# A change to a kernel

A Trainium2 kernel in raw Bass. Each change is traced through the code before it is run; then its result is given, and at the end why.

## The inputs

From the reference program:

~~~python
kernel_name = 'mk_adaln_ffn_d1_seqx_r2_5ca7ce'
_drawn_inputs = setup_inputs
def setup_inputs(seed: int=0):
    np.random.seed(seed)
    _w = jnp.asarray
    def _rec_inputs():
        import jax
        import jax.numpy as jnp
        _rk = jax.random.key(seed)
        x = -7.109e-05 + 0.9999 * jax.random.normal(jax.random.fold_in(_rk, 1), (32, 128, 2048), jnp.float32)
        _lenS = 128 - jax.random.randint(jax.random.fold_in(_rk, 7), (32,), 0, max(1, 128 // 4) + 1, jnp.int32)
        _lenS2 = 128 - jax.random.randint(jax.random.fold_in(_rk, 8), (32,), 0, max(1, 128 // 4) + 1, jnp.int32)
        itok_B_0_30 = jax.random.randint(jax.random.fold_in(_rk, 11), (32,), 0, 31, jnp.int32)
        return (x, itok_B_0_30)
    x, itok_B_0_30 = _rec_inputs()
    def _L0_cond_setup():
        import jax, jax.numpy as jnp
        import numpy as np
        B, C, D, T, S = (64, 128, 128, 2048, 32)
        key = jax.random.key(seed)
        k1, k2, k3 = jax.random.split(key, 3)
        x = jax.random.normal(k1, (B, C, T), dtype=jnp.float32)
        subjects = jax.random.randint(k2, (B,), 0, S, dtype=jnp.int64)
        weights = jax.random.normal(k3, (S, C, D), dtype=jnp.float32) * (1.0 / np.sqrt(C))
        return {'x': x, 'subjects': subjects, 'weights': weights}
    _L0_cond_all = _L0_cond_setup()
    _L0_cond_in = {k: v for k, v in _L0_cond_all.items() if k in ('weights',)}
    del _L0_cond_all
    def _L0_ffn_setup():
        import jax, jax.numpy as jnp
        import numpy as np
        BATCH, TOK, DIM, OUT = (4, 1024, 2048, 2048)
        E, R, TOP_K = (8, 16, 2)
        SCALING = 16.0 / R
        key = jax.random.key(seed)
        ks = jax.random.split(key, 6)
        return {'x': jax.random.normal(ks[0], (BATCH, TOK, DIM), dtype=jnp.float32), 'W_base': jax.random.normal(ks[1], (OUT, DIM), dtype=jnp.float32) / np.sqrt(DIM), 'b_base': jax.random.normal(ks[2], (OUT,), dtype=jnp.float32) * 0.01, 'W_gate': jax.random.normal(ks[3], (E, DIM), dtype=jnp.float32) * 0.01, 'A': jax.random.normal(ks[4], (E, R, DIM), dtype=jnp.float32) / np.sqrt(DIM), 'B': jax.random.normal(ks[5], (OUT, OUT // OUT * R * 0 + R), dtype=jnp.float32)[None].repeat(E, 0) * 0.0 + jax.random.normal(ks[5], (E, OUT, R), dtype=jnp.float32) * 0.02}
    _L0_ffn_all = _L0_ffn_setup()
    _L0_ffn_in = {k: v for k, v in _L0_ffn_all.items() if k in ('W_base', 'b_base', 'W_gate', 'A', 'B')}
    del _L0_ffn_all
    return {'x': x, 'itok_B_0_30': itok_B_0_30, 'L0_cond_weights': _L0_cond_in['weights'], 'L0_ffn_W_base': _L0_ffn_in['W_base'], 'L0_ffn_b_base': _L0_ffn_in['b_base'], 'L0_ffn_W_gate': _L0_ffn_in['W_gate'], 'L0_ffn_A': _L0_ffn_in['A'], 'L0_ffn_B': _L0_ffn_in['B']}
def setup_inputs(seed=0):
    import zlib
    import numpy as np
    out = dict(_drawn_inputs(seed))
    spreads = {}
    factors = {'L0_ffn_b_base': 8.0}
    for name, (base, spread) in spreads.items():
        noise = np.random.default_rng([zlib.crc32(name.encode()), seed]).standard_normal(out[name].shape)
        drawn = base * np.exp(spread * noise) if base else spread * noise
        out[name] = jnp.asarray(drawn.astype(out[name].dtype))
    for name, factor in factors.items():
        out[name] = (out[name] * factor).astype(out[name].dtype)
    return out
~~~

## The kernel

This version passes the check below. Parts that the changes do not touch are left out, as marked.

~~~python
from contextlib import ExitStack
import concourse.bass as bass
from concourse import mybir
P = 128
NB = 32
T = 2048
O = 2048
NP = NB // 2
KH = T // 2
C4 = 4
Q = C4 * P
NSTEP = 2 * NP
E, R = 8, 16
ER = E * R
HW = ER + E
NU = 8
# ... lines 17 to 32 left out
AX_X = mybir.AxisListType.X
NPROD = 7
A11, S1, A12, S2, A22, S4, S3 = range(NPROD)
B11, T1, B21, T2, T4, B22, T3 = range(NPROD)
U_A11, U_S1, U_A12, U_A22 = range(4)
SLOTS = 9
WHOLE = 3
NXR = 6
def adaln_ffn_kernel(nc, x, idx, w_cond, w_base, b_base, w_gate, a_lora, b_lora, out):
    part_dram = nc.dram_tensor("part_scratch", [NB, P, O], F32, kind="Internal").ap()
    h_dram = nc.dram_tensor("h_scratch", [NP, P, 2 * HW], F32, kind="Internal").ap()
    ft_dram = nc.dram_tensor("ft_scratch", [P, 3 * 2 * C4 * HW], F16, kind="Internal").ap()
    bt_dram = nc.dram_tensor("bt_scratch", [P, 2 * O], F16, kind="Internal").ap()
    wt_dram = nc.dram_tensor("wt_scratch", [NPROD, 2, P, 2, C4, Q], F16, kind="Internal").ap()
    inv_dram = nc.dram_tensor("inv_scratch", [P, O], BF16, kind="Internal").ap()
    with ExitStack() as ctx:
        def sb(name, shape, dt=F32):
            return ctx.enter_context(nc.sbuf_tensor(name, shape, dt))
        def bank(name):
            return ctx.enter_context(nc.psum_tensor(name, [P, Q], F32))
        def sem(name):
            return ctx.enter_context(nc.semaphore(name))
        TT = sb("TT", [P, NPROD, 2, 2, C4, Q], F16)
        FT = sb("FT", [P, 3, 2, C4 * HW], F16)
        BT = sb("BT", [P, 2, O], F16)
# ... lines 58 to 63 stand in the diff
        AF = sb("a_full", [P, 4, Q])
        SO = sb("s_parts", [P, SLOTS, 2, C4, P], F16)
        XR = sb("x_res", [P, NXR, Q])
        PC = sb("p_copies", [P, 3, Q])
        TM = sb("t_sums", [P, 2, Q])
# ... lines 69 to 75 left out
        pieces = late_words[:, 0:1344].bitcast(F16).rearrange("p (i q n) -> p i q n", i=NPIECE, q=NPROD)
# ... lines 77 to 93 left out
        y_inv = sb("y_inv", [P, 2, 2])
# ... lines 95 to 123 left out
        BX = [bank("bank_x0"), bank("bank_x1")]
        BY = [bank("bank_y0"), bank("bank_y1")]
        BZ = bank("bank_z")
        BD = bank("bank_d")
        BC = bank("bank_c")
        BH = bank("bank_h")
        def bank_of(g, i):
            if g == NU // 2:
                return (BX[1], BD)[i % 2]
            if g > NU // 2:
                return (BX[1], BD, BZ, BY[0])[i]
            return (BX[0], BX[1], BY[0], BY[1])[i]
# ... lines 136 to 189 left out
        xr_in = [sem(f"xr{i}_in") for i in range(NXR)]
        xr_out = [sem(f"xr{i}_out") for i in range(NXR)]
# ... lines 192 to 206 left out
        t_in = [[sem(f"t{i}_{q}_in") for q in range(NPROD)] for i in range(2)]
# ... lines 208 to 212 left out
        dve_chain = sem("dve_chain")
# ... lines 214 to 220 left out
        xp_lo = sem("xp_lo")
# ... lines 222 to 226 left out
        prod_done = sem("prod_done")
        p_copied = sem("p_copied")
        t_done = sem("t_done")
        r_ready = sem("r_ready")
        r_added = sem("r_added")
# ... lines 232 to 241 left out
        d_added = sem("d_added")
        last_added = sem("last_added")
# ... lines 244 to 275 left out
        def pair(n):
            return n % NP, n // NP
        def quads(t):
            return t.rearrange("p (c n) -> p c n", c=C4)
        def t_dst(q, u, part):
            s, r = u // 4, u % 4
# ... lines 282 to 295 stand in the diff
            return C4 * g + c + 1
        def piece(g, c, part):
            return (2 * (C4 * g + c) + part) % NPIECE
        def piece_turn(g, c, part):
            return 16 * ((2 * (C4 * g + c) + part) // NPIECE + 1)
        def xr_slot(m):
# ... lines 302 to 309 stand in the diff
        block = ctx.enter_context(nc.Block())
        @block.sync
        def _(sp):
            def load_x(n):
                p, k = pair(n)
                sp.dma_start(X[:, :, :], x[2 * p:2 * p + 2, :, k * KH:(k + 1) * KH].rearrange("b p t -> p b t")
# ... lines 316 to 321 left out
            def load_rows(g):
                k, u = g // NU, g % NU
                s, r = u // 4, u % 4
                for i in range(2):
                    o = s * KH + i * Q + r * P
                    at = (2 * g + i) % 4 + 4 * (g // (NU // 2))
                    sp.dma_start(rows_of(g, i), w_base[o:o + P, k * KH:(k + 1) * KH]).then_inc(stage_in[at], 16)
            def load_rows_ahead(g, chunks):
                s, r = g // 4, g % 4
                for i in range(2):
                    o = s * KH + i * Q + r * P
# ... lines 333 to 337 left out
            def store_piece(g, c, part):
                s, r = g // 4, g % 4
                sp.wait_ge((bg_hi, bg_lo)[part], n_chunk(g, c))
                at = piece(g, c, part)
                sp.dma_start(wt_dram[:, s, :, part, c, r * P:(r + 1) * P].rearrange("q p n -> p q n"), pieces[:, at, :, :]
                             ).then_inc(bg_out[at], 16)
            def store_inv(g):
                s, r = g // 4, g % 4
                sp.wait_ge(bg_inv, g + 1)
                sp.dma_start(inv_dram[:, s * KH:(s + 1) * KH].rearrange("p (i n) -> p i n", i=2)[:, :, r * P:(r + 1) * P],
                             inv_piece.rearrange("p (i n) -> p i n", i=2)).then_inc(bg_inv_out, 16)
# ... lines 349 to 370 stand in the diff
            sp.wait_ge(idx_in, 16)
            load_x(0)
            sp.dma_start(b_staged.rearrange("p (e n) -> p e n", e=E), b_rows).then_inc(b_in, 16)
            load_rows(1)
# ... lines 375 to 379 left out
            sp.wait_ge(xp_lo, 2)
# ... lines 381 to 387 left out
            sp.wait_ge(s_lo, NPROD)
# ... lines 389 to 407 left out
            for m in range(3):
                sp.wait_ge(xr_out[xr_slot(m)], xr_turn(m))
                load_tile(m + NXR)
            sp.wait_ge(xp_lo, 4)
            load_x(2)
            for n in range(NSTEP):
                p, k = pair(n)
# ... lines 415 to 423 left out
                for j in range(4 if n == 0 else 0, 8):
# ... lines 425 to 428 left out
                    if n == NP - 1 and j == 0:
                        sp.wait_ge(bg_out[H0_PIECE], piece_turn(NU - 1, C4 - 2, 1))
# ... lines 431 to 437 left out
                    if j == 0:
# ... lines 439 to 441 left out
                        if n + 2 < NSTEP:
                            sp.wait_ge(xp_lo, 2 * (n + 2))
                            load_x(n + 2)
                        if k == 1 and n + 1 < NSTEP:
# ... lines 446 to 452 left out
                    if m > 0 and m - 1 + NXR < 8 * NSTEP:
                        last = m - 1
                        sp.wait_ge(xr_out[xr_slot(last)], xr_turn(last))
                        load_tile(last + NXR)
# ... lines 457 to 461 left out
                        load_inv(0)
                    if n == NP - 1 and j == 6:
                        sp.wait_ge(bt_out, 16)
                        sp.dma_start(BT[:, :, :].rearrange("p s o -> p (s o)"), bt_dram).then_inc(bt_in, 16)
# ... lines 466 to 472 stand in the diff
            def link(ins):
                links[0] += 1
                ins.then_inc(pool_chain, 1)
                pool.wait_ge(pool_chain, links[0])
# ... lines 477 to 483 left out
            def w_lower(g):
                u = g % NU
                for i, q in enumerate((T1, T3, T2, T4)):
                    pool.wait_ge(w_sum_hi, 4 * g + i + 1)
# ... lines 488 to 494 stand in the diff
                chunk = full[c % 2].rearrange("p (i n) -> p i n", i=8)
                pool.wait_ge(bg_copied, n_chunk(g, c))
                nc.gpsimd.tensor_tensor(chunk[:, 5, :], chunk[:, 2, :], chunk[:, 0, :], ALU.subtract)
                link(nc.gpsimd.tensor_tensor(chunk[:, 4, :], chunk[:, 0, :], chunk[:, 1, :], ALU.subtract))
                link(nc.gpsimd.tensor_tensor(chunk[:, 6, :], chunk[:, 2, :], chunk[:, 4, :], ALU.subtract))
                nc.gpsimd.tensor_tensor(chunk[:, 7, :], chunk[:, 6, :], chunk[:, 3, :], ALU.subtract).then_inc(bg_sum, 1)
            def split_f_lo(k, dst):
                pool.wait_ge(f_hi, k + 1)
                nc.gpsimd.tensor_tensor(dst[:, 0:2, 1, :].rearrange("p f (c n) -> p f c n", n=HW),
                                        F12[k].rearrange("p (f c) n -> p f c n", f=2),
                                        dst[:, 0:2, 0, :].rearrange("p f (c n) -> p f c n", n=HW), ALU.subtract)
                nc.gpsimd.tensor_tensor(dst[:, 2, 1, :].rearrange("p (c n) -> p c n", n=HW), F21[k],
                                        dst[:, 2, 0, :].rearrange("p (c n) -> p c n", n=HW),
                                        ALU.subtract).then_inc(f_lo, 1)
            def add_r(m):
                n, j = m // 8, m % 8
                if n >= NP:
                    if j >= 4:
                        pool.wait_ge(d_added, 8 * (n - NP) + j + 1)
                    else:
                        pool.wait_ge(xr_in[xr_slot(m)], xr_turn(m))
                pool.wait_ge(r_ready, m + 1)
                nc.gpsimd.tensor_tensor(XR[:, xr_slot(m), :], XR[:, xr_slot(m), :], TM[:, m % 2, :],
                                        ALU.add).then_inc(r_added, 1)
            pool.wait_ge(b_in, 16)
            for k in range(4):
                part = nc.gpsimd.tensor_copy(
                    b_columns[:, k * Q:(k + 1) * Q].rearrange("p (j e r) -> p e j r", j=NJ // 4, e=E),
                    b_staged.rearrange("p (e j r) -> p e j r", e=E, j=NJ)[:, :, k * (NJ // 4):(k + 1) * (NJ // 4), :])
            part.then_inc(b_reordered, 1)
# ... lines 525 to 528 left out
            for k in range(2):
                ins = nc.gpsimd.tensor_tensor(F21[k], F12[k][:, C4:2 * C4, :], F12[k][:, 0:C4, :], ALU.subtract)
# ... lines 531 to 546 left out
            for n in range(NSTEP):
# ... lines 548 to 559 left out
                else:
                    for j in range(8 if n < NSTEP - 1 else 7):
                        add_r(8 * n + j)
        @block.scalar
        def _(act):
            def split_x_hi(n, i):
# ... lines 566 to 574 left out
                nc.scalar.activation(XP[:, 0, i, :], X[:, i, :], ACT.Copy, scale=xw_scale[:, i:i + 1])
                nc.scalar.activation(WCP[:, 0, i, :], WC[:, i, :], ACT.Copy,
                                     scale=xw_scale[:, 2 + i:3 + i]).then_inc(xp_hi, 1)
            def copy_a(n, u):
                act.wait_ge(cond_done, 4 * n + u + 1)
                if n > 0 and u == 0:
                    act.wait_ge(s_lo, NPROD * n)
# ... lines 582 to 586 left out
                nc.scalar.activation(AF[:, u, :], BC[:, :], ACT.Copy, scale=Y_DOWN).then_inc(af_copied, 1)
            af_of = {A11: 0, S1: 1, A12: 2, S2: 0, A22: 3, S4: 2, S3: 1}
            def s_upper(n, q):
                m = NPROD * n + q
                if n == 1 and q == S1:
                    act.wait_ge(w_sum_lo, 4 * (NU - 1) + 1)
                if m >= SLOTS:
                    before = m - SLOTS
                    act.wait_ge(prod_done, n_prod(before // NPROD, 1, before % NPROD))
                if q == S2:
                    act.wait_ge(s_sums, 3 * n + 1)
                elif q == S4:
                    act.wait_ge(s_sums, 3 * n + 2)
                elif q == S3:
# ... lines 601 to 603 left out
                nc.scalar.activation(SO[:, slot(n, q), 0, :, :], quads(AF[:, af_of[q], :]), ACT.Copy).then_inc(s_hi, 1)
            def copy_p(n, s, i):
                par = n % 2
                src, q, at, row = ((BX[s], 0, 0, 0), (BY[1], 1, 1, 1), (BX[s], 3, 0, 0), (BZ, 4, 2, 1))[i]
                act.wait_ge(prod_done, n_prod(n, s, q))
# ... lines 609 to 621 stand in the diff
                for i in range(2):
                    at = (2 * g + i) % 4 + 4 * (g // (NU // 2))
                    act.wait_ge(stage_in[at], 16 * (g % (NU // 2) // 2 + 1))
                    junk_at = ((B22, B11) if g >= NU // 2 else (B11, T1))[i]
                    ins = nc.scalar.activation(TT[:, junk_at, u // 4, :, :, u % 4 * P:(u % 4 + 1) * P],
                                               rows_of(g, i).rearrange("p (a c n) -> p a c n", a=2, c=C4), ACT.Abs,
                                               accum_out=row_sum[:, g % 2, i:i + 1])
                ins.then_inc(w_sums, 1)
            def w_upper_first(g):
# ... lines 631 to 633 left out
                nc.scalar.copy(inv_w[:, s * KH:(s + 1) * KH].rearrange("p (i n) -> p i n", i=2)[:, :, r * P:(r + 1) * P],
# ... lines 635 to 638 left out
                nc.scalar.activation(c12_of(g), bank_of(g, 0)[:, :], ACT.Copy).then_inc(w_first, 1)
                upper(g, 1, B11)
            def upper(g, i, q):
                act.wait_ge(w_tr, 4 * g + i + 1)
                nc.scalar.activation(t_dst(q, g % NU, 0), quads(bank_of(g, i)[:, :]), ACT.Copy).then_inc(w_first, 1)
            def w_upper_rest(g):
                upper(g, 2, B22)
                upper(g, 3, B21)
                for i, q in enumerate((T1, T3, T2, T4)):
                    act.wait_ge(w_sum, 4 * g + i + 1)
                    if g == NU // 2:
                        if q in (T1, T3):
                            act.wait_ge(f_lo, i + 1)
                        elif q == T2:
# ... lines 653 to 655 left out
                    nc.scalar.activation(t_dst(q, g % NU, 0), quads(t_full(g, q)), ACT.Copy).then_inc(w_sum_hi, 1)
# ... lines 657 to 659 left out
            def sum_rows_ahead(g):
                if g == 0:
                    act.wait_ge(w_sum_lo, 4 * NU)
                if g > 0:
                    for part in range(2):
                        act.wait_ge(bg_out[piece(g - 1, C4 - 1, part)], piece_turn(g - 1, C4 - 1, part))
                    act.wait_ge(bg_out[piece(g - 1, C4 - 2, 1)], piece_turn(g - 1, C4 - 2, 1))
# ... lines 667 to 671 left out
            def scale_rows_ahead(g, chunks):
                act.wait_ge(bg_scaled, g + 1)
                for i in range(2):
                    act.wait_ge(bg_rows[i], 16 * n_window(g, chunks[0]))
                    rows = halves(xp_rows[:, i, :], chunks)
                    ins = nc.scalar.activation(rows, rows, ACT.Copy, scale=row_scale[:, i:i + 1])
# ... lines 678 to 683 left out
            def copy_chunk(g, c):
# ... lines 685 to 687 left out
                else:
                    act.wait_ge(s_lo, NPROD * (n_window(g, c) + 1))
                nc.scalar.activation(full[c % 2][:, 0:Q], BD[:, :], ACT.Copy).then_inc(bg_copied, 1)
            def upper_chunk(g, c):
# ... lines 692 to 696 left out
                at = piece(g, c, 0)
                if piece_turn(g, c, 0) > 16:
                    act.wait_ge(bg_out[at], piece_turn(g, c, 0) - 16)
                nc.scalar.activation(pieces[:, at, :, :], full[c % 2][:, P:8 * P].rearrange("p (q n) -> p q n", q=NPROD),
                                     ACT.Copy).then_inc(bg_hi, 1)
            def load_weights(s, q):
                act.wait_ge(prod_done, n_prod(NP - 1, s, q))
                if s == 1 and q == 0:
                    for part in range(2):
                        act.wait_ge(bg_out[piece(NU - 1, C4 - 1, part)], piece_turn(NU - 1, C4 - 1, part))
                    act.wait_ge(bg_out[piece(NU - 1, C4 - 2, 1)], piece_turn(NU - 1, C4 - 2, 1))
                act.dma_start(TT[:, q, s, :, :, :], wt_dram[SAVED.index(q), s, :, :, :, :]).then_inc(t_in[s][q], 16)
# ... lines 709 to 712 left out
            def split_f_hi(k, dst):
                nc.scalar.activation(dst[:, 0:2, 0, :].rearrange("p f (c n) -> p f c n", n=HW),
                                     F12[k].rearrange("p (f c) n -> p f c n", f=2), ACT.Copy)
                nc.scalar.activation(dst[:, 2, 0, :].rearrange("p (c n) -> p c n", n=HW), F21[k],
                                     ACT.Copy).then_inc(f_hi, 1)
            def copy_features(j):
                act.wait_ge(a_tr, j + 1)
                nc.scalar.activation(F12[j // 2][:, j % 2 * C4:(j % 2 + 1) * C4, 0:ER], quads(BZ[:, :]),
                                     ACT.Copy).then_inc(a_copied, 1)
# ... lines 722 to 752 left out
            for k in range(2):
                nc.scalar.activation(F12[k][:, :, ER:HW],
                                     BC[:, k * 8 * E:(k + 1) * 8 * E].rearrange("p (c n) -> p c n", c=8),
                                     ACT.Copy).then_inc(f_full, 1)
# ... lines 757 to 760 left out
            nc.scalar.activation(BT_first[:, 0:O], b_transposed, ACT.Copy, scale=b_scale[:, 0:1]).then_inc(b_hi, 1)
# ... lines 762 to 794 left out
            for n in range(1, NSTEP):
                more = n + 1 < NSTEP
# ... lines 797 to 826 left out
                if n >= NP:
                    act.wait_ge(hwT_filled, n - NP + 1)
                    nc.scalar.activation(hwT[:, 0, :], BD[:, 0:2 * P], ACT.Copy).then_inc(hwT_hi, 1)
# ... lines 830 to 858 left out
                else:
# ... lines 860 to 863 left out
                    if more:
# ... lines 865 to 867 left out
                    copy_p(n, 1, U2_COPY)
                    if more:
# ... lines 870 to 874 left out
                elif chunks:
                    scale_rows_ahead(g, chunks)
                copy_p(n, 1, P4_COPY)
# ... lines 878 to 883 left out
        def _(dve):
            links = [0]
            def link(ins):
                links[0] += 1
                ins.then_inc(dve_chain, 1)
                dve.wait_ge(dve_chain, links[0])
            def power_of_two(dst, src, clamp):
                link(nc.vector.tensor_scalar(clamp, src, TINY, None, ALU.max))
                link(nc.vector.tensor_scalar(dst.bitcast(U32), clamp.bitcast(U32), EXP_MASK, None, ALU.bitwise_and))
            def find_maxima(n):
# ... lines 894 to 896 left out
                nc.vector.tensor_reduce(amax[:, 0:2], X[:, :, :], AX_X, ALU.max, apply_absolute_value=True)
# ... lines 898 to 900 left out
            def find_top(n):
# ... lines 902 to 906 left out
                nc.vector.tensor_scalar(top_diag[:, :], ident[0:4, 0:4], top_pow2[:, :], None,
                                        ALU.mult).then_inc(amax_top_ready, 1)
            def scale_x(n):
# ... lines 910 to 912 left out
                nc.vector.tensor_scalar(xw_scale[:, :], rpow2[:, :], TOP_X, None, ALU.mult).then_inc(x_scaled, 1)
                nc.vector.tensor_tensor(X[:, 1, 0:Q], X[:, 1, 0:Q], X[:, 1, Q:KH], ALU.add).then_inc(xs_added, 1)
                link(nc.vector.scalar_tensor_tensor(out=y_inv[:, n % 2, :], in0=pow2[:, 0:2], scalar=Y_UNIT,
                                                    in1=pow2[:, 2:4], op0=ALU.mult, op1=ALU.mult))
            def split_x_lo(n, i):
                dve.wait_ge(xp_hi, 2 * n + i + 1)
                nc.vector.scalar_tensor_tensor(out=XP[:, 1, i, :], in0=X[:, i, :], scalar=xw_scale[:, i:i + 1],
                                               in1=XP[:, 0, i, :], op0=ALU.mult, op1=ALU.subtract)
                nc.vector.scalar_tensor_tensor(out=WCP[:, 1, i, :], in0=WC[:, i, :], scalar=xw_scale[:, 2 + i:3 + i],
                                               in1=WCP[:, 0, i, :], op0=ALU.mult, op1=ALU.subtract).then_inc(xp_lo, 1)
            af_of = {A11: 0, S1: 1, A12: 2, S2: 0, A22: 3, S4: 2, S3: 1}
            def s_lower(n, q):
                dve.wait_ge(s_hi, n_s(n, q))
                nc.vector.tensor_tensor(SO[:, slot(n, q), 1, :, :], quads(AF[:, af_of[q], :]), SO[:, slot(n, q), 0, :, :],
# ... lines 927 to 930 left out
            def sum_s4_s3(n):
                dve.wait_ge(s_sums, 3 * n + 1)
                dve.wait_ge(s_lo, n_s(n, A12))
                nc.vector.tensor_tensor(AF[:, 2, :], AF[:, 2, :], AF[:, 0, :], ALU.subtract).then_inc(s_sums, 1)
# ... lines 935 to 944 stand in the diff
                dve.wait_ge(p_copied, n_copy(n, s, copy))
                if m >= 2:
                    dve.wait_ge(r_added, m - 1)
                nc.vector.scalar_tensor_tensor(out=TM[:, m % 2, :], in0=src[:, :],
# ... lines 949 to 961 stand in the diff
                if 0 < n <= NP:
                    dve.wait_ge(h_out, 16 * n)
                for i in range(2):
                    ins = nc.vector.scalar_tensor_tensor(out=h[:, i, :], in0=BH[:, i * HW:(i + 1) * HW],
                                                         scalar=y_inv[:, n % 2, i:i + 1], in1=inv_ag[:, :],
                                                         op0=ALU.mult, op1=ALU.mult)
                if n < NP:
                    ins.then_inc(h_ready, 1)
                else:
                    link(ins)
                    dve.wait_ge(h_in, 16 * (n - NP + 1))
                    ins = nc.vector.tensor_tensor(h[:, :, :], h[:, :, :], h0[:, :, :], ALU.add)
# ... lines 974 to 977 left out
            def route_tokens(n):
# ... lines 979 to 982 left out
                link(nc.vector.scalar_tensor_tensor(out=found[:, :, :], in0=shifted[:, :, :], scalar=0.0,
                                                    in1=iota_m8[:, :, :], op0=ALU.is_equal, op1=ALU.mult))
                link(nc.vector.tensor_reduce(first[:, :, :], found[:, :, :], AX_X, ALU.min))
                link(nc.vector.tensor_tensor(pick1[:, :, :], iota_m8[:, :, :], wide(first), ALU.is_equal))
                link(nc.vector.scalar_tensor_tensor(out=rest[:, :, :], in0=pick1[:, :, :], scalar=-1e38,
                                                    in1=shifted[:, :, :], op0=ALU.mult, op1=ALU.add))
                link(nc.vector.tensor_reduce(rest_max[:, :, :], rest[:, :, :], AX_X, ALU.max))
                link(nc.vector.tensor_tensor(found[:, :, :], rest[:, :, :], wide(rest_max), ALU.is_equal))
                link(nc.vector.tensor_tensor(found[:, :, :], found[:, :, :], iota_m8[:, :, :], ALU.mult))
                link(nc.vector.tensor_reduce(first[:, :, :], found[:, :, :], AX_X, ALU.min))
                link(nc.vector.tensor_tensor(pick2[:, :, :], iota_m8[:, :, :], wide(first), ALU.is_equal))
                link(nc.vector.tensor_tensor(pick2[:, :, :], pick1[:, :, :], pick2[:, :, :], ALU.add))
                dve.wait_ge(exps_ready, n - NP + 1)
                link(nc.vector.tensor_reduce(exp_sum[:, :, :], exps[:, :, :], AX_X, ALU.add))
                link(nc.vector.reciprocal(rtop[:, :, :], exp_sum[:, :, :]))
                link(nc.vector.tensor_tensor(top_p[:, :, :], exps[:, :, :], wide(rtop), ALU.mult))
                link(nc.vector.tensor_tensor(top_p[:, :, :], top_p[:, :, :], pick2[:, :, :], ALU.mult))
                link(nc.vector.tensor_reduce(top_sum[:, :, :], top_p[:, :, :], AX_X, ALU.add))
                link(nc.vector.reciprocal(rtop[:, :, :], top_sum[:, :, :]))
                link(nc.vector.scalar_tensor_tensor(out=route[:, :, :], in0=top_p[:, :, :], scalar=SCALING,
                                                    in1=wide(rtop), op0=ALU.mult, op1=ALU.mult))
            def weigh_features(n):
                if n > NP:
                    dve.wait_ge(hwT_filled, n - NP)
                for i in range(2):
                    ins = nc.vector.tensor_tensor(
                        hw[:, i, :].rearrange("p (e r) -> p e r", e=E),
                        h[:, i, 0:ER].rearrange("p (e r) -> p e r", e=E),
                        route[:, i, :].rearrange("p (e a) -> p e a", a=1).to_broadcast([P, E, R]), ALU.mult)
                link(ins)
                link(nc.vector.tensor_tensor(hw[:, :, :], hw[:, :, :],
                                             inv_b[:, :].rearrange("p (a n) -> p a n", a=1).to_broadcast([P, 2, P]),
                                             ALU.mult))
# ... lines 1016 to 1018 left out
                if n > NP:
                    dve.wait_ge(d_added, 8 * (n - NP))
                link(nc.vector.tensor_scalar(hw_inv[:, :], hw_pow2[:, :, 0], 1.0 / TOP, None, ALU.mult))
                nc.vector.scalar_tensor_tensor(out=hw[:, :, :], in0=hw[:, :, :], scalar=TOP,
                                               in1=hw_rpow2[:, :, :].to_broadcast([P, 2, P]),
                                               op0=ALU.mult, op1=ALU.mult).then_inc(hw_ready, 1)
            def split_hwT_lo(n):
                dve.wait_ge(hwT_hi, n - NP + 1)
                nc.vector.scalar_tensor_tensor(out=hwT[:, 1, :], in0=BD[:, 0:2 * P], scalar=1.0, in1=hwT[:, 0, :],
                                               op0=ALU.mult, op1=ALU.subtract).then_inc(hwT_ready, 1)
            def add_delta(n, j):
                m = 8 * n + j
                dve.wait_ge(delta_done, 8 * (n - NP) + j + 1)
                if j < 4:
# ... lines 1033 to 1039 stand in the diff
            def w_scales(g):
                dve.wait_ge(w_sums, g + 1)
                power_of_two(row_pow2[:, :], row_sum[:, g % 2, :], row_clamped[:, :])
                link(nc.vector.reciprocal(row_rpow2[:, :], row_pow2[:, :]))
                if g > 1:
# ... lines 1045 to 1047 left out
                for i in range(2):
                    nc.vector.tensor_scalar(diag[g % 2][:, i, :], ident[:, :], row_rpow2[:, i:i + 1], TOP_W,
                                            ALU.mult, ALU.mult)
                    ins = nc.vector.tensor_scalar(diag_inv[:, i, :], ident[:, :], row_pow2[:, i:i + 1], 1.0 / TOP_W,
                                                  ALU.mult, ALU.mult)
                ins.then_inc(w_diag, 1)
            def lower(g, q, src):
                nc.vector.scalar_tensor_tensor(out=t_dst(q, g, 1), in0=quads(src[:, :]), scalar=1.0,
                                               in1=t_dst(q, g, 0), op0=ALU.mult, op1=ALU.subtract).then_inc(w_lo, 1)
# ... lines 1057 to 1083 left out
            def scales_ahead(g):
# ... lines 1085 to 1090 left out
                nc.vector.tensor_scalar(row_scale[:, :], row_rpow2[:, :], TOP_W, None, ALU.mult).then_inc(bg_scaled, 1)
                for i in range(2):
                    ins = nc.vector.tensor_scalar(diag_inv[:, i, :], ident[:, :], row_pow2[:, i:i + 1], 1.0 / TOP_W,
                                                  ALU.mult, ALU.mult)
# ... lines 1095 to 1103 left out
            def lower_chunk(g, c):
# ... lines 1105 to 1107 left out
                at = piece(g, c, 1)
                if piece_turn(g, c, 1) > 16:
                    dve.wait_ge(bg_out[at], piece_turn(g, c, 1) - 16)
                nc.vector.tensor_tensor(pieces[:, at, :, :], full[c % 2][:, P:8 * P].rearrange("p (q n) -> p q n", q=NPROD),
# ... lines 1112 to 1133 left out
            nc.vector.tensor_scalar(agb_diag_inv[:, 0:P], ident[:, :], agb_pow2[:, :], 1.0 / TOP_A,
                                    ALU.mult, ALU.mult).then_inc(agb_diag, 1)
            dve.wait_ge(agb_diag, 1)
            agb_scales(1, E)
            nc.vector.tensor_scalar(agb_diag_inv[0:E, P:P + E], ident[0:E, 0:E], agb_pow2[0:E, :], 1.0 / TOP_A,
                                    ALU.mult, ALU.mult).then_inc(agb_diag, 1)
            nc.vector.tensor_scalar(g_staged, g_staged, agb_rpow2[0:E, :], TOP_A,
                                    ALU.mult, ALU.mult).then_inc(g_scaled, 1)
# ... lines 1142 to 1154 left out
            nc.vector.tensor_scalar(agb_diag_inv[:, 0:P], ident[:, :], agb_pow2[:, :], 1.0 / TOP,
                                    ALU.mult, ALU.mult).then_inc(agb_diag, 1)
# ... lines 1157 to 1164 left out
            nc.vector.scalar_tensor_tensor(out=BT_first[:, O:2 * O], in0=b_transposed, scalar=b_scale[:, :],
                                           in1=BT_first[:, 0:O], op0=ALU.mult, op1=ALU.subtract).then_inc(b_lo, 1)
# ... lines 1167 to 1196 left out
            finish(0, 1, C12)
# ... lines 1198 to 1201 left out
            finish(0, 1, C21)
            finish(0, 1, C22)
            for n in range(1, NSTEP):
                more, second = n + 1 < NSTEP, n >= NP
# ... lines 1206 to 1213 left out
                if n > NP and more:
                    find_top(n + 1)
                if second:
# ... lines 1217 to 1220 left out
                finish(n, 0, C11)
                if more:
# ... lines 1223 to 1225 left out
                if second:
                    split_hwT_lo(n)
                if more:
# ... lines 1229 to 1234 left out
                finish(n, 0, C12)
                if whole:
                    lower_chunk(g, chunks[3])
                if second:
                    add_delta(n, 0)
                finish(n, 0, C21)
                finish(n, 0, C22)
                if second and more:
                    s_lower(n + 1, A11)
                if second:
                    add_delta(n, 1)
                if not second:
# ... lines 1247 to 1250 left out
                    finish(n, 1, C11)
# ... lines 1252 to 1255 left out
                    s_lower(n + 1, S3)
                else:
                    if more:
                        s_lower(n + 1, S1)
                        sum_s2(n + 1)
# ... lines 1261 to 1267 stand in the diff
                        sum_s4_s3(n + 1)
                        s_lower(n + 1, A22)
                    add_delta(n, 4)
                    if more:
                        s_lower(n + 1, S4)
# ... lines 1273 to 1276 left out
                if n + 2 < NSTEP:
                    find_maxima(n + 2)
                finish(n, 1, C12)
                if second:
                    add_delta(n, 6)
# ... lines 1282 to 1287 stand in the diff
                nc.tensor.matmul(dst, lhs[0], rhs[0], start=start, stop=False, skip_group_check=chained)
                nc.tensor.matmul(dst, lhs[0], rhs[1], start=False, stop=False, skip_group_check=chained)
                return nc.tensor.matmul(dst, lhs[1], rhs[0], start=False, stop=stop, skip_group_check=chained)
            def spread(g):
# ... lines 1292 to 1294 left out
                for i in range(2):
                    mm = nc.tensor.matmul(BH[:, i * P:(i + 1) * P], ones[:, :], diag_inv[:, i, :], start=True, stop=True)
                mm.then_inc(w_spread, 1)
            def w_quad(g, i):
# ... lines 1299 to 1306 left out
                elif g == late_unit and i == 1:
                    pe.wait_ge(agb_inv, 2)
                elif g == late_unit and i >= 2:
                    consumed(g, i - 2)
                elif g == late_unit + 1 and i < 2:
                    consumed(g - 1, i + 2)
                elif g == late_unit + 1 and i == 2:
                    pe.wait_ge(p_copied, n_copy(0, 0, P4_COPY))
                elif g == late_unit + 1 and i == 3:
                    pe.wait_ge(t_done, n_tile(0, 0, C11))
                block_of, half = ((1, 0), (0, 0), (1, 1), (0, 1))[i]
                rows = rows_of(g, block_of)
                for c in range(C4):
                    mm = nc.tensor.matmul(bank_of(g, i)[:, c * P:(c + 1) * P],
                                          rows[:, half * Q + c * P:half * Q + (c + 1) * P],
                                          diag[g % 2][:, block_of, :], start=True, stop=True)
                mm.then_inc(w_tr, 1)
# ... lines 1324 to 1327 left out
            def cond(n, u):
                i, half = ((0, 0), (1, 0), (0, 1), (1, 1))[u]
                pe.wait_ge(xp_lo, 2 * n + 1 + i)
                if n > 0 or u > 0:
                    pe.wait_ge(af_copied, 4 * n + u)
                for c in range(C4):
                    ts = slice(half * Q + c * P, half * Q + (c + 1) * P)
                    mm = three(BC[:, c * P:(c + 1) * P], [XP[:, s, i, ts] for s in range(2)],
                               [WCP[:, s, i, :] for s in range(2)], True, True)
                mm.then_inc(cond_done, 1)
            def product(n, s, q):
# ... lines 1339 to 1341 left out
                if n == 0:
# ... lines 1343 to 1345 left out
                    elif q == 1:
                        pe.wait_ge(w_lo, 3 * unit + 3)
                        pe.wait_ge(w_sum_lo, 4 * unit + 1)
                    elif q == 3:
                        pe.wait_ge(w_sum_lo, 4 * unit + 3)
                    elif q == 4:
# ... lines 1352 to 1354 left out
                if q == 0 and n > 0:
                    pe.wait_ge(t_done, n_tile(n - 1, s, C22))
                elif q == 1 and before >= 0:
                    pe.wait_ge(t_done, n_tile(before // 2, before % 2, C12))
                elif q == 2 and before >= 0:
                    pe.wait_ge(t_done, n_tile(before // 2, before % 2, C11))
                elif q == 3:
                    pe.wait_ge(p_copied, n_copy(n, s, P1_COPY))
                elif q == 4 and before >= 0:
                    pe.wait_ge(p_copied, n_copy(before // 2, before % 2, P4_COPY))
                elif q == 5:
                    pe.wait_ge(p_copied, n_copy(n, s, P5_COPY))
                elif q == 6:
# ... lines 1368 to 1373 stand in the diff
                               opens and c == 0, c == C4 - 1, q not in (2, 4))
                mm.then_inc(prod_done, 1)
            def cond_after(n):
                if n < NP:
                    return {(0, 5): U_A11, (0, 6): U_S1, (1, 0): U_A12, (1, 1): U_A22}
# ... lines 1379 to 1388 left out
            def make_features(n):
# ... lines 1390 to 1394 left out
                if n > NP:
                    pe.wait_ge(d_added, 8 * (n - NP))
                for i, terms in enumerate((((A11, 0), (A12, 1)), ((S1, 0), (A22, 2)))):
                    for t, (q, f) in enumerate(terms):
                        for c in range(C4):
                            mm = three(BH[:, i * HW:(i + 1) * HW], [SO[:, slot(n, q), part, c, :] for part in range(2)],
                                       [FT[:, f, part, c * HW:(c + 1) * HW] for part in range(2)],
                                       t == c == 0, t == 1 and c == C4 - 1)
                mm.then_inc(h_done, 1)
            def spread_ahead(g):
                pe.wait_ge(bg_diag, g + 1)
                for i in range(2):
                    mm = nc.tensor.matmul(BD[:, i * P:(i + 1) * P], ones[:, :], diag_inv[:, i, :], start=True, stop=True)
                mm.then_inc(bg_spread, 1)
            def turn_chunk(g, c):
# ... lines 1410 to 1414 left out
                for i, (block_of, half) in enumerate(((1, 0), (0, 0), (1, 1), (0, 1))):
                    mm = nc.tensor.transpose(BD[:, i * P:(i + 1) * P],
                                             xp_rows[:, block_of, half * Q + c * P:half * Q + (c + 1) * P], ident[:, :])
                mm.then_inc(bg_tr, 1)
            def transpose_hw(n):
                pe.wait_ge(hw_ready, n - NP + 1)
                if n > NP:
                    pe.wait_ge(d_added, 8 * (n - NP))
                for i in range(2):
# ... lines 1424 to 1430 stand in the diff
                        pe.wait_ge(bt_in, 16)
                elif j == 1:
                    pe.wait_ge(h_ready, n + 1)
                else:
                    pe.wait_ge(d_added, 8 * (n - NP) + j - 1)
                three((BD, BH)[j % 2][:, :], [hwT[:, part, i * P:(i + 1) * P] for part in range(2)],
                      [BT[:, part, o:o + Q] for part in range(2)], True, True).then_inc(delta_done, 1)
            pe.wait_ge(consts, E + 2)
            def transpose_a(j):
                if j > 0:
                    pe.wait_ge(a_copied, j)
                for c in range(C4):
                    ts = slice(j * Q + c * P, j * Q + (c + 1) * P)
                    mm = nc.tensor.matmul(BZ[:, c * P:(c + 1) * P], a_staged[:, ts], agb_diag_f, start=True, stop=True)
                mm.then_inc(a_tr, 1)
            def transpose_b(j):
# ... lines 1447 to 1450 left out
                for c in range(C4):
                    mm = nc.tensor.transpose(BD[:, c * P:(c + 1) * P],
                                             b_columns[:, (C4 * j + c) * P:(C4 * j + c + 1) * P], ident[:, :])
                mm.then_inc(b_tr, 1)
# ... lines 1455 to 1481 left out
            for c in range(16):
                mm = nc.tensor.transpose(BC[:, c * E:(c + 1) * E], g_staged[:, c * P:(c + 1) * P], ident[0:E, 0:E])
            mm.then_inc(g_tr, 1)
# ... lines 1485 to 1516 left out
            for q in range(NPROD):
# ... lines 1518 to 1521 left out
            for n in range(1, NSTEP):
                more, second = n + 1 < NSTEP, n >= NP
# ... lines 1524 to 1529 left out
                if more:
# ... lines 1531 to 1533 left out
                for q in range(1, NPROD):
# ... lines 1535 to 1537 left out
                    if q == 2 and more:
                        spread_maxima(n + 1)
                    if q == 4 and second:
                        transpose_hw(n)
                    if more and (0, q) in cond_after(n):
# ... lines 1543 to 1555 stand in the diff
_INS = ['x', 'itok_B_0_30', 'L0_cond_weights', 'L0_ffn_W_base', 'L0_ffn_b_base', 'L0_ffn_W_gate', 'L0_ffn_A',
        'L0_ffn_B']
_OUTS = [((NB, P, O), 'float32')]
def kernel(**inputs):
    import numpy as _np
# ... lines 1561 to 1569 left out
    for i, (shape, dtype) in enumerate(_OUTS):
# ... lines 1571 to 1576 left out
~~~

## The check

Each version is built for the chip and then run in the instruction-level simulator with its race detector on. The run must end, and the outputs must be finite and agree with the reference within bounds. A version can fail by a data race, a semaphore race, a deadlock, NaN or inf, wrong values, a read of memory that it has not written, or a refusal by the build. The simulator fills memory that was never written with NaN and refuses most reads of bytes that still belong to an earlier tile. The race detector takes semaphore waits and drains, with what follows from them, as order. Queue order serves between TensorE's matmuls and transposes, except in the row-tile case below; on another engine it does not order a compute instruction's write after an earlier compute instruction's read, whatever the distance. It also counts as data races, when nothing orders them, two engines on one PSUM bank and 32-partition quadrant, reads included; two matmuls from different row tiles of one tiling mode into one bank and quadrant; and two Pool instructions in which different Q7 cores both read or both write the same 16 partitions, the cores being counted from each operand's start partition. A wait on an engine's compute instruction covers its earlier compute instructions. Most reads of SBUF or PSUM bytes last written under another tensor's name are refused, padding included.

## Change 1, to the kernel above

~~~diff
--- before.py
+++ after.py
@@ -58,6 +58,7 @@
         bias = BT[:, :, :].rearrange("p s o -> p (s o)").bitcast(F32)
         inv_w = sb("inv_w", [P, O], BF16)
         X = sb("x", [P, 2, KH])
+        last_p1 = X[:, 0, 0:Q]
         XP = sb("x_parts", [P, 2, 2, KH], F16)
         WC = sb("w_cond", [P, 2, P])
         WCP = sb("w_cond_parts", [P, 2, 2, P], F16)
@@ -282,14 +283,19 @@
             return TT[:, q, s, part, :, r * P:(r + 1) * P]
         def slot(n, q):
             return (NPROD * n + q) % SLOTS
+        LAST_PRODUCTS = (0, 1, 3, 4, 5, 6, 2)
+        LAST_TILES = (1, 2, 3, 0)
+        def is_last(n, s):
+            return n == NSTEP - 1 and s == 1
         def n_prod(n, s, q):
-            return 2 * NPROD * n + NPROD * s + q + 1
+            at = LAST_PRODUCTS.index(q) if is_last(n, s) else q
+            return 2 * NPROD * n + NPROD * s + at + 1
         P1_COPY, P5_COPY, U2_COPY, P4_COPY = range(4)
         def n_copy(n, s, i):
             return 4 * (2 * n + s) + i + 1
         C11, C12, C21, C22 = range(4)
         def n_tile(n, s, c):
-            return 4 * (2 * n + s) + c + 1
+            return 4 * (2 * n + s) + (LAST_TILES.index(c) if is_last(n, s) else c) + 1
         def n_s(n, q):
             return NPROD * n + q + 1
         def n_chunk(g, c):
@@ -302,8 +308,10 @@
             return m % NXR
         def xr_turn(m):
             return 16 * (m // NXR + 1)
-        def tile_of(j):
-            s, c = j // 4, j % 4
+        def tile_of(m):
+            s, c = m % 8 // 4, m % 4
+            if is_last(m // 8, s):
+                c = LAST_TILES[c]
             return c // 2, s * KH + (c % 2) * Q
         H0_PIECE = piece(NU - 1, C4 - 2, 1)
         assert H0_PIECE == 1
@@ -349,22 +357,26 @@
             def load_inv(s):
                 sp.dma_start(inv_w[:, s * KH:(s + 1) * KH], inv_dram[:, s * KH:(s + 1) * KH]).then_inc(inv_in[s], 16)
             def load_tile(m):
-                n, j = m // 8, m % 8
-                p, k = pair(n)
-                i, o = tile_of(j)
+                p, k = pair(m // 8)
+                i, o = tile_of(m)
                 src = x if k == 0 else part_dram
                 sp.dma_start(XR[:, xr_slot(m), :], src[2 * p + i, :, o:o + Q]).then_inc(xr_in[xr_slot(m)], 16)
             def store_tile(m):
                 n, j = m // 8, m % 8
                 p, k = pair(n)
-                i, o = tile_of(j)
+                i, o = tile_of(m)
                 if k == 1 and j < 4:
                     sp.wait_ge(d_added, 8 * (n - NP) + j + 1)
                 elif m < 8 * NSTEP - 1:
                     sp.wait_ge(r_added, m + 1)
-                else:
-                    sp.wait_ge(last_added, 1)
                 dst = part_dram if k == 0 else out
+                if m == 8 * NSTEP - 1:
+                    for half in range(2):
+                        cols = slice(half * (Q // 2), (half + 1) * (Q // 2))
+                        sp.wait_ge(last_added, half + 1)
+                        sp.dma_start(out[2 * p + i, :, o + cols.start:o + cols.stop], XR[:, xr_slot(m), cols]
+                                     ).then_inc(xr_out[xr_slot(m)], 16)
+                    return
                 sp.dma_start(dst[2 * p + i, :, o:o + Q], XR[:, xr_slot(m), :]).then_inc(xr_out[xr_slot(m)], 16)
             sp.dma_start(idx_sb[:, :], idx.rearrange("(a b) -> a b", a=1)).then_inc(idx_in, 16)
             load_rows(0)
@@ -466,7 +478,7 @@
                 if n == NP - 1:
                     load_inv(1)
             for i in range(NXR):
-                sp.wait_ge(xr_out[i], 16 * ((8 * NSTEP - 1 - i) // NXR + 1))
+                sp.wait_ge(xr_out[i], 16 * ((8 * NSTEP - 1 - i) // NXR + 1 + ((8 * NSTEP - 1) % NXR == i)))
         @block.gpsimd
         def _(pool):
             links = [0]
@@ -488,7 +500,7 @@
                     nc.gpsimd.tensor_tensor(t_dst(q, u, 1), quads(t_full(g, q)), t_dst(q, u, 0),
                                             ALU.subtract).then_inc(w_sum_lo, 1)
             def add_bias(m):
-                _, o = tile_of(m % 8)
+                _, o = tile_of(m)
                 pool.wait_ge(xr_in[xr_slot(m)], xr_turn(m))
                 link(nc.gpsimd.tensor_tensor(XR[:, xr_slot(m), :], XR[:, xr_slot(m), :], bias[:, o:o + Q], ALU.add))
             def add_up(g, c):
@@ -609,13 +621,17 @@
                 before = 2 * n + s - 1
                 if i == P1_COPY and before >= 0:
                     act.wait_ge(t_done, n_tile(before // 2, before % 2, C12))
-                elif i == U2_COPY:
+                elif i == U2_COPY and not is_last(n, s):
                     act.wait_ge(t_done, n_tile(n, s, C11))
                 elif i == P5_COPY and before >= 0:
                     act.wait_ge(t_done, n_tile(before // 2, before % 2, C22))
                 elif i == P4_COPY and before >= 0:
                     act.wait_ge(t_done, n_tile(before // 2, before % 2, C21))
-                nc.scalar.activation(PC[:, at, :], src[:, :], ACT.Copy,
+                dst = PC[:, at, :]
+                if i == P1_COPY and is_last(n, s):
+                    act.wait_ge(xp_lo, 2 * NSTEP)
+                    dst = last_p1
+                nc.scalar.activation(dst, src[:, :], ACT.Copy,
                                      scale=y_inv[:, par, row:row + 1]).then_inc(p_copied, 1)
             def sum_rows(g):
                 k, u = g // NU, g % NU
@@ -935,10 +951,10 @@
                 dve.wait_ge(af_copied, 4 * n + U_A22 + 1)
                 nc.vector.tensor_tensor(AF[:, 1, :], AF[:, 3, :], AF[:, 0, :], ALU.subtract).then_inc(s_sums, 1)
             def finish(n, s, c):
-                m = 8 * n + 4 * s + c
+                m = n_tile(n, s, c) - 1
                 src, at, q, copy, op = ((BY[0], 0, 2, P1_COPY, ALU.add), (BY[1], 0, 5, U2_COPY, ALU.add),
                                         (BX[s], 2, 6, P4_COPY, ALU.subtract), (BX[s], 1, 6, P5_COPY, ALU.add))[c]
-                _, o = tile_of(m % 8)
+                _, o = tile_of(m)
                 dve.wait_ge(prod_done, n_prod(n, s, q))
                 if n == NP and c == C11:
                     dve.wait_ge(inv_in[s], 16)
@@ -949,13 +965,23 @@
                                                scalar=y_inv[:, n % 2, c // 2:c // 2 + 1],
                                                in1=PC[:, at, :], op0=ALU.mult, op1=op).then_inc(t_done, 1)
                 dve.wait_ge(t_done, m + 1)
-                if m < 8 * NSTEP - 1:
-                    nc.vector.tensor_tensor(TM[:, m % 2, :], TM[:, m % 2, :], inv_w[:, o:o + Q],
-                                            ALU.mult).then_inc(r_ready, 1)
-                else:
-                    link(nc.vector.tensor_tensor(TM[:, m % 2, :], TM[:, m % 2, :], inv_w[:, o:o + Q], ALU.mult))
-                    dve.wait_ge(d_added, 8 * NP)
-                    nc.vector.tensor_tensor(XR[:, xr_slot(m), :], XR[:, xr_slot(m), :], TM[:, m % 2, :],
+                nc.vector.tensor_tensor(TM[:, m % 2, :], TM[:, m % 2, :], inv_w[:, o:o + Q],
+                                        ALU.mult).then_inc(r_ready, 1)
+            def finish_last():
+                m = 8 * NSTEP - 1
+                n = NSTEP - 1
+                _, o = tile_of(m)
+                dve.wait_ge(p_copied, n_copy(n, 1, P1_COPY))
+                dve.wait_ge(r_added, m - 1)
+                dve.wait_ge(d_added, 8 * NP)
+                for half in range(2):
+                    cols = slice(half * (Q // 2), (half + 1) * (Q // 2))
+                    tm = TM[:, m % 2, cols]
+                    dve.wait_ge(prod_done, n_prod(n, 1, 2) + half)
+                    link(nc.vector.scalar_tensor_tensor(out=tm, in0=(BZ, BY[0])[half][:, cols], scalar=y_inv[:, n % 2, 0:1],
+                                                        in1=last_p1[:, cols], op0=ALU.mult, op1=ALU.add))
+                    link(nc.vector.tensor_tensor(tm, tm, inv_w[:, o + cols.start:o + cols.stop], ALU.mult))
+                    nc.vector.tensor_tensor(XR[:, xr_slot(m), cols], XR[:, xr_slot(m), cols], tm,
                                             ALU.add).then_inc(last_added, 1)
             def features(n):
                 dve.wait_ge(h_done, n + 1)
@@ -1033,7 +1059,7 @@
                     dve.wait_ge(r_added, m + 1)
                 else:
                     dve.wait_ge(xr_in[xr_slot(m)], xr_turn(m))
-                i, _ = tile_of(j)
+                i, _ = tile_of(m)
                 nc.vector.scalar_tensor_tensor(out=XR[:, xr_slot(m), :], in0=(BD, BH)[j % 2][:, :],
                                                scalar=hw_inv[:, i:i + 1], in1=XR[:, xr_slot(m), :],
                                                op0=ALU.mult, op1=ALU.add).then_inc(d_added, 1)
@@ -1261,7 +1287,7 @@
                     add_delta(n, 2)
                     if more:
                         s_lower(n + 1, A12)
-                    finish(n, 1, C11)
+                        finish(n, 1, C11)
                     add_delta(n, 3)
                     if more:
                         s_lower(n + 1, S2)
@@ -1282,6 +1308,7 @@
                     add_delta(n, 7)
                 finish(n, 1, C21)
                 finish(n, 1, C22)
+            finish_last()
         @block.tensor
         def _(pe):
             def three(dst, lhs, rhs, start, stop, chained=False):
@@ -1368,6 +1395,15 @@
                     pe.wait_ge(p_copied, n_copy(n, s, U2_COPY))
                 dst = (BX[s], BY[1], BY[0], BX[s], BZ, BY[1], BX[s])[q]
                 opens = q in (0, 1, 2, 4)
+                if is_last(n, s) and q == 2:
+                    pe.wait_ge(p_copied, n_copy(n, s, P4_COPY))
+                    for half in range(2):
+                        cols = slice(half * (Q // 2), (half + 1) * (Q // 2))
+                        for c in range(C4):
+                            mm = three((BZ, BY[0])[half][:, cols], [SO[:, slot(n, q), part, c, :] for part in range(2)],
+                                       [TT[:, q, s, part, c, cols] for part in range(2)], c == 0, c == C4 - 1)
+                        mm.then_inc(prod_done, 1)
+                    return
                 for c in range(C4):
                     mm = three(dst[:, :], [SO[:, slot(n, q), part, c, :] for part in range(2)],
                                [TT[:, q, s, part, c, :] for part in range(2)],
@@ -1424,7 +1460,7 @@
                     mm = nc.tensor.transpose(BD[:, i * P:(i + 1) * P], hw[:, i, :], ident[:, :])
                 mm.then_inc(hwT_filled, 1)
             def delta(n, j):
-                i, o = tile_of(j)
+                i, o = tile_of(8 * n + j)
                 if j == 0:
                     pe.wait_ge(hwT_ready, n - NP + 1)
                     if n == NP:
@@ -1543,13 +1579,13 @@
                         cond(n + 1, cond_after(n)[0, q])
                     if q == 6 and second:
                         delta(n, 0)
-                for q in range(NPROD):
+                for at, q in enumerate(range(NPROD) if more else LAST_PRODUCTS):
                     product(n, 1, q)
                     if more and (1, q) in cond_after(n):
                         cond(n + 1, cond_after(n)[1, q])
-                    if second and q < 6:
-                        delta(n, q + 1)
-                        if q == 5:
+                    if second and at < 6:
+                        delta(n, at + 1)
+                        if at == 5:
                             delta(n, 7)
                 if ahead_chunks and ahead_chunks[0] == 0:
                     spread_ahead(ahead)
~~~

### Trace

**Step 1. The hunks.**
- `last_p1 = X[:, 0, 0:Q]`: a view of tensor `x`, no new space.
- `LAST_PRODUCTS`, `LAST_TILES`, `is_last`: `n_prod` and `n_tile` are permuted for n=31, s=1.
- `tile_of(m)` takes the global tile number and permutes m=252..255.
- `load_tile` and `store_tile` use it; tile 255 is stored in two halves on `xr_out[3]`, gated by `last_added` 1 and 2.
- The final `xr_out` waits gain one turn for the slot of tile 255.
- `add_bias`, `add_delta`, `delta`: `tile_of` of the global number.
- `copy_p`: the last P1 copy goes to `last_p1` after `xp_lo` 64; the last U2 copy drops its wait on C11.
- `finish` takes m from `n_tile`; `finish_last` is new (TM, XR, BZ, BY[0], `last_p1`).
- The DVE loop skips `finish(31, 1, C11)` and calls `finish_last()` at the end.
- `product`: the last q=2 runs as two column halves, into BZ and BY[0], two `prod_done`.
- The PE loop uses `LAST_PRODUCTS` at n=31 and moves the deltas by position.

**Step 2. Do the counts match program order?** Before s=1 of n=31, `prod_done` is 14·31+7 = 441. PE then issues q = 0,1,3,4,5,6,2: 442, 443, 444, 445, 446, 447, then 448 and 449 for the halves. `n_prod` gives q0 442, q1 443, q3 444, q4 445, q5 446, q6 447, q2 448; `finish_last` waits 448+half. All agree. `t_done` is 252 before; C12, C21, C22 map to 253, 254, 255, and DVE issues exactly that order. `finish` then has m = 252, 253, 254, and `r_ready` ends at 255. Pool does `add_r` for j<7 at n=31, last m=254, needing `r_ready` 255. These agree.

**Step 3. Does the tile geometry agree?** `tile_of(252)`: s=1, c=LAST_TILES[0]=1, giving row 0, column KH+Q, which is C12, and `finish` C12 has m=252. 253 is C21, 254 is C22, 255 gives c=0, so row 0, column KH, which is C11. `delta(31, j)`, `add_delta(31, j)`, `load_tile` and `store_tile` all pass the same m, so hwT row, BT columns, loaded partial and store match. `y_inv[:, n % 2, 0:1]` in `finish_last` is c//2 for C11. The partials loaded in permuted order were stored at n=15, and their slots have been waited on many times since.

**Step 4. Does the new PE order deadlock?** PE at n=31, s=1: product 0, delta 1; 1, delta 2; 3, delta 3; 4, delta 4; 5, delta 5; 6, delta 6, delta 7; then product 2. DVE: C11, C12 (s=0), add 0, C21, C22, add 1, add 2, add 3, add 4, ..., finish C12, add 6, add 7, C21, C22, `finish_last`; the spot of add 5 is left out, before finish C12 on the printed count.
- delta j (j>1) waits for `d_added` of j−2. Delta 6 needs add 4, which needs delta 4 after product 4: earlier.
- Product 3 needs the P1 copy: `prod_done` 442, `t_done` 250, `xp_lo` 64. None depends on product 3.
- Product 5 needs the P5 copy: 443 and `t_done` 252, which DVE gives before add 1.
- Product 6 needs the U2 copy: 444. With the old wait on C11 kept, this would be circular, since C11 now comes last; the change removes it.
- finish C12 needs 446 and U2. Add 6 needs delta 6 after product 6, which does not need finish C12.
- Product 2 needs the P4 copy: 445 and C21 of (31,0).
- The load of tile 255 follows the store of 249, which needs add 1.

No cycle appears in the printed lines.

**Step 5. Is PC[0] still safe without the U2 wait?** The U2 copy writes PC[:,0], whose last reader is `finish(31,0,C12)`. The last P1 copy waits `t_done` `n_tile(31,0,C12)` = 250 earlier in the ACT stream, so U2 is behind that wait. The new P1 value is no longer in PC[0], so U2 destroys nothing that C11 needs.

**Step 6. Who else uses the bytes of `last_p1`?** X row 0 is read by ACT in the x_hi split and by DVE in `split_x_lo`. `split_x_lo(31, 1)` waits `xp_hi` 64 and then raises `xp_lo` to 64; the P1 copy waits `2 * NSTEP` = 64. That covers the DVE reads and, through `xp_hi`, ACT's own earlier reads. `load_x` stops at n=31, since `n + 2 < NSTEP` guards it. The bytes are written and read under the name `x`. DVE reads after `p_copied` P1.

**Step 7. PSUM banks of the split product.** Half 0 writes BZ[:,0:256]. BZ's reader is the P4 copy, and `pe.wait_ge(p_copied, n_copy(n, s, P4_COPY))` covers it. Half 1 writes BY[0][:,256:512], whose last reader is `finish(31,0,C11)`; the q==2 branch waits `t_done` 249 with before=62. DVE reads BZ while PE writes BY[0], which are different banks, so the collision that the Trainium skill's PSUM page warns of does not arise. C21 and C22 read BX[1], and C12 reads BY[1], none written after 447. Each half starts at c=0 and stops at c=3 in its own bank; the bank-wide clear of written bits hits no open group.

**Step 8. `finish_last` on DVE.** It waits `r_added` 254, so `add_r(253)`, the last reader of TM[1], is done. `d_added` 128 makes add 7, the last write of XR slot 255%6=3, complete, and that add had waited for the load. Each dependent pair is joined by `link`; the final add raises `last_added`. Half 1 touches other columns of TM and XR, so SP's store of half 0 runs beside it on disjoint bytes. Operands are one PSUM input plus SBUF, fp32, which is legal by the PSUM page's rule of at most one PSUM tensor input.

**Step 9. The end waits.** Slot 3 holds m = 3, 9, ..., 255: 43 stores, the last as two DMAs, 44·16 = 704. The wait: (255−3)//6+1 = 43, plus 1. The DMA page warns about two DMAs in flight on one semaphore, but only the full total is waited on there, so no partial count is used. The other slots are unchanged.

**Step 10. Remaining places.** SO's A12 slot and TT[:,2,1] have no later writer at n=31. `finish(n,1,C11)` for n=16..30 keeps its place under `if more`. `add_r(252..254)` waits `d_added` 125..127 as before.

**Step 11. Weighing.** No fault was found. The riskiest new access is the P1 copy into X, closed by `act.wait_ge(xp_lo, 2 * NSTEP)`; next is half 0 into BZ, closed by the P4_COPY wait. The left-out ACT ordering and aliases are the residual doubt. The forecast is a pass.

Verdict before the run: it passes the check (chance of passing: 90 in 100).

### Result

The version passed the check. It also gave the right result on a Trainium2 chip.

## Why change 1 passed

A near version failed with a data race:

~~~text
PsumBankConflict: PSUM bank conflict (core 0): DVE READ(bank_y0) and the earlier PE WRITE(bank_y0) both use PSUM bank 2, partitions 0-31, and nothing orders them: the earlier instruction is PE instruction #9279 and engine DVE is only synchronized with PE instructions through #9267.
Prior Instruction I-22110 :  PE Matmult out=[dt.float32@bank_y0_set+256:[[512, 128], [1, 256]]] in=[dt.float16@TT_set+22272:[[57344, 128], [1, 256]], dt.float16@s_parts_set+3968:[[9216, 128], [1, 128]]] start_tensor_calc=False stop_tensor_calc=True tile_size=(128, 128) tile_position=(0, 0)  update:S[prod_done]++1
[cut]
~~~

From that version to this one:

~~~diff
--- before.py
+++ after.py
@@ -979,5 +979,5 @@
                     tm = TM[:, m % 2, cols]
                     dve.wait_ge(prod_done, n_prod(n, 1, 2) + half)
-                    link(nc.vector.scalar_tensor_tensor(out=tm, in0=BY[0][:, cols], scalar=y_inv[:, n % 2, 0:1],
+                    link(nc.vector.scalar_tensor_tensor(out=tm, in0=(BZ, BY[0])[half][:, cols], scalar=y_inv[:, n % 2, 0:1],
                                                         in1=last_p1[:, cols], op0=ALU.mult, op1=ALU.add))
                     link(nc.vector.tensor_tensor(tm, tm, inv_w[:, o + cols.start:o + cols.stop], ALU.mult))
@@ -1397,8 +1397,9 @@
                 opens = q in (0, 1, 2, 4)
                 if is_last(n, s) and q == 2:
+                    pe.wait_ge(p_copied, n_copy(n, s, P4_COPY))
                     for half in range(2):
                         cols = slice(half * (Q // 2), (half + 1) * (Q // 2))
                         for c in range(C4):
-                            mm = three(dst[:, cols], [SO[:, slot(n, q), part, c, :] for part in range(2)],
+                            mm = three((BZ, BY[0])[half][:, cols], [SO[:, slot(n, q), part, c, :] for part in range(2)],
                                        [TT[:, q, s, part, c, cols] for part in range(2)], c == 0, c == C4 - 1)
                         mm.then_inc(prod_done, 1)
~~~

The easiest place to break is the last product, which DVE drains half by half while PE may still be writing the other half. `dve.wait_ge(prod_done, n_prod(n, 1, 2) + half)` is 448 for half 0, and nothing makes DVE wait for half 1 (449) before that first read. Different columns are no protection: the check counts one PSUM bank and 32-partition quadrant, and the PSUM page says a different address in the same bank × quadrant still collides.

The near version put both halves in `BY[0]`. Its message names a PE write at `bank_y0_set+256`, so half 1, as instruction #9279, with DVE synchronized only through #9267. Half 1 has 4 × 3 = 12 matmuls, and 9279 − 9267 = 12, so DVE had been synchronized exactly through half 0. The DVE reader is likely the half 0 `scalar_tensor_tensor`.

Here `(BZ, BY[0])[half][:, cols]`, in both engines, puts half 0 in `bank_z`, so DVE reads BZ while PE writes `bank_y0`. Borrowing BZ needs its last reader finished: the P4 copy reads it, and `pe.wait_ge(p_copied, n_copy(n, s, P4_COPY))` orders the new write after it. BZ without that wait was not run. The passing run and the chip run agree.

The trace in hindsight. The forecast was right. Step 7 decided it: it saw that half 0 and half 1 lie in different banks and that the P4 copy is waited on, which are the lines the near version lacks. Step 11 ranks the copy into X above the BZ write; the near run shows that the bank choice was a real risk. No conclusion is false, but two steps are loose. Step 6's list of the readers of X row 0 omits `find_maxima`, which reads `X[:, :, :]` on DVE; its last call comes before `split_x_lo(31, 1)`, so the same wait covers it. Step 8's "fp32" fits the instruction that reads PSUM, but `inv_w` in the next one is BF16. Step 7's `before=62` rests on a left-out definition, though it fits `t_done` 249; the printed code leaves out the spot of add 5, as step 4 says. The pass settles in the simulator the doubt over the left-out ACT order and aliases, and the chip gave the right result.

To carry over. When a product is split so that one engine drains the first part while TensorE still writes the second, check that the parts lie in different PSUM banks, not merely in different columns, and that a borrowed bank's last reader is waited on.
